# A change to a kernel

A Trainium2 kernel in Tile for eight cores. Each change is traced through the code before it is run; then its result is given, and at the end why.

## The inputs

From the reference program:

~~~python
kernel_name = 'mk_decoder_postln_d1_seqx_r8_a50914'
~~~

The reference program's inputs, by name, type and shape, before any split over the cores:

~~~text
x: bfloat16 [32, 128, 128]
ctx_1024: bfloat16 [32, 128, 128]
L0_attn_W_q: bfloat16 [128, 128]
L0_attn_W_k: bfloat16 [128, 128]
L0_attn_W_v: bfloat16 [128, 128]
L0_attn_W_o: bfloat16 [128, 128]
L0_attn_W_down_kv: bfloat16 [128, 32]
L0_attn_W_up_k: bfloat16 [32, 128]
L0_attn_W_up_v: bfloat16 [32, 128]
L0_xattn_Wv: bfloat16 [128, 128]
L0_xattn_bv: bfloat16 [128]
L0_xattn_Wo: bfloat16 [128, 128]
L0_xattn_bo: bfloat16 [128]
L0_ffn_ln_g: bfloat16 [128]
L0_ffn_ln_b: bfloat16 [128]
L0_ffn_router_w: bfloat16 [128, 8]
L0_ffn_eg: bfloat16 [8, 128]
L0_ffn_eb: bfloat16 [8, 128]
L0_ffn_W1: bfloat16 [8, 128, 512]
L0_ffn_b1: bfloat16 [8, 512]
L0_ffn_W2: bfloat16 [8, 128, 512]
L0_ffn_b2: bfloat16 [8, 512]
L0_ffn_Wo: bfloat16 [8, 512, 128]
L0_ffn_bo: bfloat16 [8, 128]
~~~

## The kernel

This version passes the check below. Parts that the changes do not touch are left out, as marked.

~~~python
import contextlib
import numpy as np
from concourse import mybir, bass, dve_ops
F32 = mybir.dt.float32
BF = mybir.dt.bfloat16
FH = mybir.dt.float16
I32 = mybir.dt.int32
U32 = mybir.dt.uint32
ALU = mybir.AluOpType
AF = mybir.ActivationFunctionType
AX = mybir.AxisListType
ET = mybir.EngineType
NOVT = 4
NOVB = 2 * NOVT
W0, W1_, W2_, W3_, W4, W5, W6, W7, W8, W9, W10 = (0, 0, 0, 0, 0, 0, 0, 0, 0, 0, 0)
def input_shard_spec():
    m = ("core_a", "core_b", "hbm")
    return {"x": (m, None, None), "ctx_1024": (m, None, None)}
def _pack(parts):
    off, cols, o = {}, [], 0
    for n, a in parts:
        a = np.asarray(a)
        full = np.zeros((128, a.shape[1]), a.dtype)
        full[: a.shape[0]] = a
        off[n] = (o, o + a.shape[1])
        cols.append(full)
        o += a.shape[1]
    return off, np.ascontiguousarray(np.concatenate(cols, axis=1))
# ... lines 29 to 77 left out
def kernel(tc, ins, outs):
    nc = tc.nc
    A = lambda n: ins["L0_attn_" + n]
    X = lambda n: ins["L0_xattn_" + n]
    Fi = lambda n: ins["L0_ffn_" + n]
    x, ctx, out = ins["x"], ins["ctx_1024"], outs[0]
    mm = nc.tensor.matmul
    V = nc.vector
    PO = nc.gpsimd
    tt, ts, stt = V.tensor_tensor, V.tensor_scalar, V.scalar_tensor_tensor
    act = nc.scalar.activation
    SC = float(1.0 / np.sqrt(128.0))
    def mmx(out, lhsT, rhs, start, stop, **k):
        mm(out, lhsT=lhsT, rhs=rhs, start=start, stop=stop, skip_group_check=True, **k)
    def bc(ap, shape):
        return ap.to_broadcast(shape)
    def row(ap):
        return ap.rearrange("p (o t) -> p o t", o=1)
    with tc.sbuf_pool(name="sb", bufs=1) as P1, tc.sbuf_pool(name="sb2", bufs=3) as P2, contextlib.ExitStack() as ctx_stack:
        def sb(shape, dt, name):
            return P1.tile(shape, dt, name=name)
        def rot(shape, dt, name):
            return P2.tile(shape, dt, name=name)
# ... lines 101 to 110 left out
        def K(n, r0=0, r1=128):
            t, a, b = ctab[n]
            return t[r0:r1, a:b]
# ... lines 114 to 117 left out
        cols = sb([128, 3], BF, "cols"); rw = sb([128, 8], BF, "rw"); bor = sb([128, 128], BF, "bor")
        eg8 = sb([8, 2, 128], BF, "eg8"); b18 = sb([128, 512], BF, "b18"); b28 = sb([8, 512], BF, "b28"); bo8 = sb([128, 128], BF, "bo8")
        W1 = sb([128, 8, 512], BF, "W1"); W2 = sb([128, 8, 512], BF, "W2"); W3 = sb([128, 8, 4, 128], BF, "W3")
        onesm = sb([128, 128], FH, "onesm"); identh = sb([128, 128], FH, "identh")
        wt = sb([128, 512], FH, "wt")
        V.memset(wt[:], 1.0)
        PO.memset(onesm[:], 1.0)
        PO.affine_select(out=identh[:], in_=onesm[:], pattern=[[-1, 128]], compare_op=ALU.is_equal, fill=0.0, base=0, channel_multiplier=1)
        S, C, G_ = nc.sync.dma_start, nc.scalar.dma_start, PO.dma_start
        S(out=wk[:], in_=A("W_k")[:, :])
        C(out=wv[:], in_=A("W_v")[:, :])
        S(out=xt[:], in_=x.rearrange("b s d -> s b d"))
        C(out=wd[:], in_=A("W_down_kv")[:, :])
        for hl in range(2):
            C(out=wu[32 * hl:32 * hl + 32, 0, :], in_=A("W_up_k")[:, :])
        S(out=wq[:], in_=A("W_q")[:, :])
        S(out=cq[0][0][:], in_=cq[0][1][:, :])
        for hl in range(2):
            G_(out=wu[32 * hl:32 * hl + 32, 1, :], in_=A("W_up_v")[:, :])
        G_(out=wo[:], in_=A("W_o")[:, :])
        G_(out=cq[2][0][:], in_=cq[2][1][:, :])
        G_(out=ct[:], in_=ctx.rearrange("b s d -> s b d"))
        G_(out=cq[1][0][:], in_=cq[1][1][:, :])
        S(out=xwv[:], in_=X("Wv")[:, :])
        S(out=xwo[:], in_=X("Wo")[:, :])
        with nc.allow_non_contiguous_dma("columns"):
            S(out=cols[:, 0:1], in_=X("bv").rearrange("(p o) -> p o", o=1))
            S(out=cols[:, 1:2], in_=Fi("ln_g").rearrange("(p o) -> p o", o=1))
            S(out=cols[:, 2:3], in_=Fi("ln_b").rearrange("(p o) -> p o", o=1))
        V.memset(bor[:], 0.0)
        V.memset(b18[:], 0.0)
        V.memset(bo8[:], 0.0)
        epst = sb([128, 2], F32, "epst")
        V.memset(epst[:, 0:1], 1e-5)
        V.memset(epst[:, 1:2], 1e-10)
        S(out=bor[0:1, :], in_=X("bo").rearrange("(o p) -> o p", o=1))
        S(out=rw[:], in_=Fi("router_w")[:, :])
        S(out=eg8[:, 0, :], in_=Fi("eg")[:, :])
        S(out=eg8[:, 1, :], in_=Fi("eb")[:, :])
        S(out=b18[0:8, :], in_=Fi("b1")[:, :])
        S(out=b28[:], in_=Fi("b2")[:, :])
        S(out=bo8[0:8, :], in_=Fi("bo")[:, :])
        S(out=W1[:], in_=Fi("W1").rearrange("e d h -> d e h"))
        S(out=W2[:], in_=Fi("W2").rearrange("e d h -> d e h"))
        S(out=W3[:].rearrange("p e c d -> p (e c) d"), in_=Fi("Wo").rearrange("e (c p) d -> p (e c) d", p=128))
        stW = [[sb([128, 2, 512], BF, f"stA{k}"), sb([128, 4, 128], BF, f"stB{k}")] for k in range(NOVB)]
        ident = identh[:]
        vx = sb([128, 4, 16, 2, 9], FH, "vx")
        Mp = sb([128, 4, 128], FH, "Mp")
        PO.memset(Mp[:], 0.0)
        for hv in range(2):
            PO.memset(vx[64 * hv:64 * hv + 64, :, :, hv, 8:9], 1.0)
            PO.memset(vx[64 * hv:64 * hv + 64, :, :, 1 - hv, 8:9], 0.0)
        PO_ = ctx_stack.enter_context(tc.psum_pool(name="po", bufs=1))
        PM = ctx_stack.enter_context(tc.psum_pool(name="pm", bufs=1))
        ps_stack = ctx_stack.enter_context(contextlib.ExitStack())
        PP = ps_stack.enter_context(tc.psum_pool(name="ps", bufs=1))
        def psum(shape, dt=F32):
            return PM.tile(shape, dt, name="m", bufs=3)
        late = []
        def sbank(k):
            return late[0].tile([128, 512], F32, name="x", bufs=4) if late else PP.tile([128, 512], F32, name=f"s{k}", bufs=2)
        with tc.manual_schedule():
            def warm(n, dst, start=False, w=None):
                w = w or dst.shape[-1]
                for _ in range(n):
                    mmx(dst[:, 0:w], wt[:, 0:128], wt[:, 0:w], start, False)
            st_ps = psum([128, 256])
            mmx(st_ps[:, 0:128], wk[:], ident, True, False)
            mmx(st_ps[:, 128:256], wv[:], ident, False, True)
            ST = sb([128, 256], BF, "ST")
            V.tensor_copy(out=ST[:], in_=st_ps[:])
            mt_ps = psum([64, 128])
            for i in range(2):
                for hl in range(2):
                    mmx(mt_ps[32 * hl:32 * hl + 32, :], wd[:], ST[:, 128 * i:128 * i + 128], i == 0, i == 1, tile_position=(0, 32 * hl))
            xT_ps = psum([128, 512])
            for b in range(4):
                mmx(xT_ps[:, b * 128:(b + 1) * 128], xt[:, b, :], ident, b == 0, b == 3)
            MT = sb([64, 128], FH, "MT")
# ... lines 198 to 214 left out
            for bh in range(2):
                sl = slice(256 * bh, 256 * bh + 256)
                act(out=kT[:, sl], in_=k_ps[bh][:, 0:256], func=AF.Copy)
                for j in range(4):
                    (V if bh == 0 else PO).tensor_scalar(out=km[:, j, sl], in0=kT[:, sl], scalar1=K("mask")[:, j:j + 1], scalar2=None, op0=ALU.mult)
                if bh == 0:
                    act(out=qx[:, :, :, 0, :], in_=qv, func=AF.Copy)
                    tt(out=qx[:, :, ::-1, 1, :], in0=qv, in1=bc(K("ftab").rearrange("p (o h t) -> p o h t", o=1, h=2), [128, 4, 2, 64]), op=ALU.mult)
            av_ps = psum([128, 128])
            mmx(av_ps[:], MT[:], wu[:, 1, :], True, True)
            act(out=Av[:], in_=av_ps[:], func=AF.Copy)
            WoX = sb([128, 4, 128], FH, "WoX")
            wx_ps = PO_.tile([128, 4, 128], F32, name="o", bufs=1)
# ... lines 228 to 238 left out
            def score_ops(n, k):
                bp, g = units[n]
                s2 = sbank(k)
                ops = []
                for j in range(4):
                    for b in range(2):
                        for h in range(2):
                            bb = 2 * bp + b
                            ops.append((s2[64 * h:64 * h + 64, :].rearrange("p (b j t) -> p b j t", b=2, j=4)[:, b, j, :],
                                        km[32 * g:32 * g + 32, j, bb * 128 + 64 * h:bb * 128 + 64 * h + 64],
                                        qx[32 * g:32 * g + 32, bb, h, k, :], j == 0 and b == 0, j == 3 and b == 1, (32 * g, 64 * h)))
                return s2, ops
            def scores(a, b):
# ... lines 252 to 256 left out
                for o_, l_, r_, st_, sp_, tp in seq:
                    mmx(o_, l_, r_, st_, sp_, tile_position=tp)
                if ob_:
                    sd = rot([128, 512], FH, "sd")
                    tt(out=sd[:].rearrange("p (q t) -> p q t", t=64), in0=sb_[:].rearrange("p (q t) -> p q t", t=64), in1=bc(row(K("dec")), [128, 8, 64]), op=ALU.mult)
                    sds[b] = sd
                if oa:
                    pr = P2.tile([128, 2, 2, 4, 64], FH, name="pr", bufs=4)
# ... lines 265 to 269 left out
            def pv(bp, g, pr, o_ps):
                for b in range(2):
                    for jj in range(2):
                        pair = 2 * g + jj
                        for k in range(2):
                            for hp in range(2):
                                oo = o_ps[64 * hp:64 * hp + 64, b, pair]
                                mmx(oo if k == 0 else oo[:, ::-1, :], pr[:, k, b, 2 * jj + hp, :],
                                    vx[:, 2 * bp + b, 2 * pair + hp].rearrange("p a c -> p (a c)"),
                                    g == 0 and b == 0 and jj == 0 and k == 0, g == 3 and b == 1 and jj == 1 and k == 1, tile_position=(0, 64 * hp))
            z1t, oTt, ont = {}, {}, {}
            def fin_a(bp, o_ps):
                bs = slice(2 * bp, 2 * bp + 2)
                o_v = o_ps[:, 0:288].rearrange("p (b a h d) -> p b a h d", b=2, a=8, h=2)
                V.reciprocal(out=bl[:, bs], in_=o_v[:, :, :, :, 8:9])
                on = rot([128, 32, 8], FH, "on")
                tt(out=on[:], in0=o_v.rearrange("p b a h d -> p (b a h) d")[:, :, 0:8], in1=bc(bl[:, bs].rearrange("p b a h o -> p (b a h) o"), [128, 32, 8]), op=ALU.mult)
                ont[bp] = on
            def fin_z(bp, za, zb):
                z1t[bp] = [za[:, 0:128], zb[:, 0:128] if zb is not None else za[:, 128:256]]
                for b in range(2):
                    mmx(z1t[bp][b], xT[:, (2 * bp + b) * 128:(2 * bp + b + 1) * 128], ident, b == 0 or zb is not None, False)
            def fin_b(bp):
                on = ont[bp]
                oT_ps = psum([128, 2, 128], FH)
                for b in range(2):
                    nc.tensor.transpose(oT_ps[:, b, :], on[:, 16 * b:16 * b + 16].rearrange("p a b -> p (a b)"), ident)
                oT = rot([128, 2, 128], FH, "oT")
                if bp == 0:
                    V.tensor_copy(out=oT[:], in_=oT_ps[:])
                else:
                    act(out=oT[:], in_=oT_ps[:], func=AF.Copy)
                oTt[bp] = oT
            def fin_c(bp):
                z1, oT = z1t[bp], oTt[bp]
                bs = slice(2 * bp, 2 * bp + 2)
                for b in range(2):
                    for hp in range(2):
                        for half in range(2):
                            mmx(z1[b][64 * half:64 * half + 64, :], oT[:, b, 64 * hp:64 * hp + 64], WoX[:, 2 * half + hp, :], False, hp == 1, tile_position=(0, 64 * half))
            def fin_s(bp):
                z1 = z1t[bp]
                bs = slice(2 * bp, 2 * bp + 2)
                s6 = [rot([128, 6], F32, f"bnst{b}") for b in range(2)]
                for b in range(2):
                    V.bn_stats(out=s6[b][:], in_=z1[b])
                for b in range(2):
                    V.bn_aggr(out=mv1[:, 2 * bp + b, :], in_=s6[b][:])
                act(out=lv1[:, bs], in_=mv1[:, bs, 1], func=AF.Ln, bias=epst[:, 0:1])
                act(out=rs1[:, bs], in_=lv1[:, bs], func=AF.Exp, scale=-0.5)
            def fin_d(bp):
                z1 = z1t[bp]
                bs = slice(2 * bp, 2 * bp + 2)
                b0 = 2 * bp
                stt(out=nm1[:, bs], in0=mv1[:, bs, 0], scalar=-1.0, in1=rs1[:, bs], op0=ALU.mult, op1=ALU.mult)
                def on_v(dst, b):
                    ts(out=dst[:, b0 + b, :], in0=z1[b], scalar1=mv1[:, b0 + b, 0:1], scalar2=rs1[:, b0 + b:b0 + b + 1], op0=ALU.subtract, op1=ALU.mult)
                def on_a(dst, b):
                    act(out=dst[:, b0 + b, :], in_=z1[b], func=AF.Identity, scale=rs1[:, b0 + b:b0 + b + 1], bias=nm1[:, b0 + b:b0 + b + 1])
                on = on_v if bp else on_a
                on(x1h, 0)
                on(x1h, 1)
                fx[bp] = on_a
            fx = {}
            def fin_x(bp):
                fx[bp](x1, 0)
                fx[bp](x1, 1)
            bd = sb([128, 4, 32], FH, "bd"); gm = sb([128, 4, 32], F32, "gm"); nmx = sb([128, 4], F32, "nmx")
            pe = sb([128, 4, 32], F32, "pe"); sm = sb([128, 4], F32, "sm"); rsm = sb([128, 4, 1], F32, "rsm")
            o1 = sb([128, 512], FH, "o1")
            def xat_a(bp):
                b0 = 2 * bp
                g_ps = psum([128, 2, 32])
                for b in range(2):
                    for g in range(4):
                        mmx(g_ps[32 * g:32 * g + 32, b, :], x1h[:, b0 + b, 32 * g:32 * g + 32], ct[:, b0 + b, 32 * g:32 * g + 32], b == 0, b == 1, tile_position=(0, 32 * g))
                bs = slice(b0, b0 + 2)
                stt(out=gm[:, bs, :], in0=g_ps[:], scalar=SC, in1=bc(row(K("neg")), [128, 2, 32]), op0=ALU.mult, op1=ALU.add)
                V.tensor_reduce(out=nmx[:, bs], in_=gm[:, bs, :], axis=AX.X, op=ALU.max, negate=True)
            def xat_e(bp):
                b0 = 2 * bp
                for b in range(b0, b0 + 2):
                    act(out=pe[:, b, :], in_=gm[:, b, :], func=AF.Exp, bias=nmx[:, b:b + 1], accum_out=sm[:, b:b + 1])
            def xat_b(bp):
                b0 = 2 * bp
                bs = slice(b0, b0 + 2)
                V.reciprocal(out=rsm[:, bs, 0], in_=sm[:, bs])
                tt(out=bd[:, bs, :], in0=pe[:, bs, :], in1=bc(rsm[:, bs], [128, 2, 32]), op=ALU.mult)
                o1_ps = psum([128, 256])
                for b in range(2):
                    for g in range(4):
                        mmx(o1_ps[32 * g:32 * g + 32, b * 128:(b + 1) * 128], bd[32 * g:32 * g + 32, b0 + b, :],
                            vpT[32 * g:32 * g + 32, (b0 + b) * 128:(b0 + b + 1) * 128], b == 0, b == 1, tile_position=(32 * g, 32 * g))
                o1t[bp] = o1_ps
            o1t = {}
            def xat_c(bp):
                V.tensor_copy(out=o1[:, 256 * bp:256 * bp + 256], in_=o1t[bp][:])
            colf = sb([128, 3], F32, "colf"); rwf = sb([128, 8], F32, "rwf"); GCr = sb([128, 136], F32, "GCr"); rl = sb([128, 8], FH, "rl")
            PO.tensor_copy(out=colf[:], in_=cols[:])
            PO.tensor_copy(out=rwf[:], in_=rw[:])
            PO.tensor_scalar(out=GCr[:, 128:136], in0=rwf[:], scalar1=colf[:, 1:2], scalar2=None, op0=ALU.mult)
            PO.tensor_scalar(out=GCr[:, 0:128], in0=K("cent"), scalar1=colf[:, 1:2], scalar2=None, op0=ALU.mult)
            wT = sb([128, 2, 128], BF, "wT"); cT = sb([128, 512], BF, "cT"); vpT = sb([128, 512], FH, "vpT")
            GC = sb([128, 264], FH, "GC"); brow = sb([128, 8], F32, "brow"); egT = sb([128, 6, 8], F32, "egT"); B2x = sb([128, 8, 4, 128], BF, "B2x")
            rh = GC[:, 128:136]
            gcp = []
            def prep(n):
                if n == 1:
                    wt_ps = psum([128, 2, 128], F32)
                    mmx(wt_ps[:, 0, :], xwv[:], ident, True, True)
                    mmx(wt_ps[:, 1, :], xwo[:], ident, False, True)
                    V.tensor_copy(out=wT[:], in_=wt_ps[:])
                    cT_ps = psum([128, 512], F32)
                    for bb_ in range(4):
                        mmx(cT_ps[:, bb_ * 128:(bb_ + 1) * 128], ct[:, bb_, :], ident, bb_ == 0, bb_ == 3)
                    V.tensor_copy(out=cT[:], in_=cT_ps[:])
                if n == 2:
                    vp_ps = psum([128, 512])
                    mmx(vp_ps[:], wT[:, 0, :], cT[:], True, True)
                    ts(out=vpT[:], in0=vp_ps[:], scalar1=colf[:, 0:1], scalar2=None, op0=ALU.add)
                if n == 3:
                    gc_ps = psum([128, 272])
                    mmx(gc_ps[:, 0:136], K("cent"), GCr[:], True, False)
                    mmx(gc_ps[:, 136:264], bc(cols[:, 2:3], [128, 128]), K("centh"), False, False)
                    mmx(gc_ps[:, 264:272], bc(cols[:, 2:3], [128, 128]), rw[:], False, True)
                    gcp.append(gc_ps)
                if n == 6:
                    gc_ps = gcp[0]
                    V.tensor_copy(out=GC[:], in_=gc_ps[:, 0:264])
                    tt(out=rl[:], in0=gc_ps[:, 128:136], in1=rh, op=ALU.subtract)
                    V.tensor_copy(out=brow[:], in_=gc_ps[:, 264:272])
                if n == 7:
                    eg_ps = psum([128, 6, 8])
                    for w in range(2):
                        mmx(eg_ps[:, w, :], eg8[:, w, :], identh[0:8, 0:8], w == 0, False)
                    for c in range(4):
                        mmx(eg_ps[:, 2 + c, :], b28[:, c * 128:(c + 1) * 128], identh[0:8, 0:8], False, c == 3)
                    V.tensor_copy(out=egT[:], in_=eg_ps[:])
                if n in (4, 5):
                    for e in range(4 * (n - 4), 4 * (n - 4) + 4):
                        PO.tensor_copy(out=B2x[:, e], in_=bc(egT[:, 2:6, e:e + 1], [128, 4, 128]))
            scores(None, 0)
            scores(0, 1)
            ts(out=vx[:, :, :, 1, 0:8], in0=vv, scalar1=K("mAB")[:, 1:2], scalar2=None, op0=ALU.mult)
            scores(1, 2)
            z2s = sb([128, 4, 128], F32, "z2s")
            mv2 = sb([128, 4, 2], F32, "mv2"); lv2 = sb([128, 2, 4], F32, "lv2"); rs3 = sb([128, 4], F32, "rs3"); rs2 = sb([128, 4], F32, "rs2")
            sd3 = sb([128, 4], F32, "sd3"); eq3 = sb([128, 4], F32, "eq3")
            nTh = sb([128, 512], FH, "nTh"); nTl = sb([128, 512], FH, "nTl"); dg = sb([128, 4, 128], FH, "dg")
            vs = sb([128, 4], F32, "vs"); junk = sb([128, 4, 128], FH, "junk"); vt = sb([128, 4], F32, "vt")
            x2 = sb([128, 4, 128], F32, "x2")
            m8 = sb([128, 4, 8], F32, "m8"); i8 = sb([128, 4, 8], U32, "i8"); lg = sb([128, 4, 8], F32, "lg")
            z2, xct, nTt, lgt = {}, {}, {}, {}
            def z_in(bp):
                z2[bp] = sbank(bp) if bp else sbank(0)
                mmx(z2[bp][:, 0:256], K("row0"), bc(row(bor[:]), [128, 2, 128]), True, False)
            def z_a(bp):
                for b in range(2):
                    mmx(z2[bp][:, b * 128:b * 128 + 128], o1[:, (2 * bp + b) * 128:(2 * bp + b + 1) * 128], wT[:, 1, :], False, b == 1)
                tt(out=z2s[:, 2 * bp:2 * bp + 2, :], in0=z2[bp][:, 0:256].rearrange("p (b d) -> p b d", b=2), in1=x1[:, 2 * bp:2 * bp + 2, :], op=ALU.add)
            def z_t(bp):
                nT_ps = psum([128, 256])
                for b in range(2):
                    nc.tensor.transpose(nT_ps[:, b * 128:(b + 1) * 128], z2s[:, 2 * bp + b, :], K("identf"))
                nTt[bp] = nT_ps
            def z_s(bp):
                s6 = [rot([128, 6], F32, f"bnst{b}") for b in range(2)]
                for b in range(2):
                    V.bn_stats(out=s6[b][:], in_=z2s[:, 2 * bp + b, :])
                for b in range(2):
                    V.bn_aggr(out=mv2[:, 2 * bp + b, :], in_=s6[b][:])
            def z_b(bp):
                sl = slice(256 * bp, 256 * bp + 256)
                bs = slice(2 * bp, 2 * bp + 2)
                act(out=nTh[:, sl], in_=nTt[bp][:], func=AF.Copy)
                tt(out=nTl[:, sl], in0=nTt[bp][:], in1=nTh[:, sl], op=ALU.subtract)
                act(out=lv2[:, 0, bs], in_=mv2[:, bs, 1], func=AF.Ln, bias=epst[:, 1:2], scale=1.0 + 1e-5)
                act(out=sd3[:, bs], in_=lv2[:, 0, bs], func=AF.Exp, scale=0.5)
                act(out=rs3[:, bs], in_=lv2[:, 0, bs], func=AF.Exp, scale=-0.5)
                for b in range(2 * bp, 2 * bp + 2):
                    act(out=dg[:, b, :], in_=ident, func=AF.Copy, scale=sd3[:, b:b + 1])
            def z_x2(bp):
                bs = slice(2 * bp, 2 * bp + 2)
                act(out=lv2[:, 1, bs], in_=mv2[:, bs, 1], func=AF.Ln, bias=epst[:, 0:1])
                act(out=rs2[:, bs], in_=lv2[:, 1, bs], func=AF.Exp, scale=-0.5)
                PO.tensor_scalar(out=eq3[:, bs], in0=mv2[:, bs, 1], scalar1=1e-5, scalar2=1e-10, op0=ALU.mult, op1=ALU.add)
                for b in range(2 * bp, 2 * bp + 2):
                    PO.tensor_scalar(out=x2[:, b, :], in0=z2s[:, b, :], scalar1=mv2[:, b, 0:1], scalar2=rs2[:, b:b + 1], op0=ALU.subtract, op1=ALU.mult)
            def z_b2(bp):
                lg_ps = psum([128, 2, 8])
                lgt[bp] = lg_ps
                xct[bp] = sbank(bp)
                xc_ps = xct[bp][:, 0:256].rearrange("p (b d) -> p b d", b=2)
                for b in range(2):
                    nh = nTh[:, (2 * bp + b) * 128:(2 * bp + b + 1) * 128]
                    mmx(lg_ps[:, b, :], nh, rh, b == 0, False)
                    mmx(lg_ps[:, b, :], nh, rl[:], False, False)
                    mmx(xc_ps[:, b, :], nh, GC[:, 0:128], b == 0, False)
                for b in range(2):
                    mmx(lg_ps[:, b, :], nTl[:, (2 * bp + b) * 128:(2 * bp + b + 1) * 128], rh, False, b == 1)
            def z_b3(bp):
                xc_ps = xct[bp][:, 0:256].rearrange("p (b d) -> p b d", b=2)
                for b in range(2):
                    mmx(xc_ps[:, b, :], dg[:, 2 * bp + b, :], GC[:, 136:264], False, b == 1)
            def z_c(bp):
                xc_ps = xct[bp][:, 0:256].rearrange("p (b d) -> p b d", b=2)
                for b in range(2 * bp, 2 * bp + 2):
                    act(out=junk[:, b, :], in_=xc_ps[:, b % 2, :], func=AF.Square, accum_out=vs[:, b:b + 1])
            def z_r(bp):
                for b in range(2):
                    bb = 2 * bp + b
                    stt(out=lg[:, bb, :], in0=lgt[bp][:, b, :], scalar=rs3[:, bb:bb + 1], in1=brow[:], op0=ALU.mult, op1=ALU.add)
                for b in range(2 * bp, 2 * bp + 2):
                    V.max(out=m8[:, b, :], in_=lg[:, b, :])
                for b in range(2 * bp, 2 * bp + 2):
                    V.max_index(out=i8[:, b, :], in_max=m8[:, b, :], in_values=lg[:, b, :])
            def acc_init(bp, js=range(4)):
                for j in js:
                    for b in (2 * bp, 2 * bp + 1):
                        mmx(acc[32 * b:32 * b + 32, j, :], K("identf")[:, j::4], x2[:, b, :], j == 0, False, tile_position=(0, 32 * b))
            for n in range(8):
                bp, g = units[n]
                if n < 5:
                    scores(n + 2, n + 3)
                if g == 0:
                    o_ps = sbank(0) if bp else PO_.tile([128, 512], F32, name="o", bufs=1)
                    o_v = o_ps[:, 0:288].rearrange("p (b a h d) -> p b a h d", b=2, a=8, h=2)
                pv(bp, g, prs[n], o_v)
                if n == 0:
                    prep(1)
                if n == 1:
                    prep(2)
                if n == 2:
                    prep(7)
                    prep(4)
                    prep(5)
                if n == 3:
                    fin_a(0, o_ps)
                if n == 4:
                    scores(7, 8)
                    fin_z(0, PO_.tile([128, 512], F32, name="o", bufs=1), None)
                    fin_b(0)
                if n == 7:
                    fin_a(1, o_ps)
                    fin_c(0)
            fin_z(1,sbank(0),sbank(1))
            fin_b(1)
            fin_s(0)
            prep(3)
            prep(6)
            fin_d(0)
            fin_c(1)
            fin_s(1)
            xat_a(0)
            z_in(0)
            xat_e(0)
            fin_d(1)
            xat_b(0)
            fin_x(0)
            xat_a(1)
            xat_e(1)
            xat_c(0)
            z_a(0)
            fin_x(1)
            xat_b(1)
            z_t(0)
            z_in(1)
            xat_c(1)
            z_s(0)
            z_a(1)
            z_b(0)
            z_x2(0)
            z_b2(0)
            z_t(1)
            z_s(1)
            z_b3(0)
            z_r(0)
            z_b(1)
            z_c(0)
            z_b2(1)
            z_b3(1)
            acc = PO_.tile([128, 4, 128], F32, name="o", bufs=1)
            acc_init(0, (0, 1))
            z_r(1)
            z_c(1)
            dl = sb([128, 4], F32, "dl"); ex = sb([128, 4], F32, "ex")
            idf = sb([128, 4, 2], F32, "idf")
            oh = sb([128, 4, 2, 8], FH, "oh")
            def top2():
                V.tensor_copy(out=idf[:], in_=i8[:, :, 0:2])
                tt(out=dl[:], in0=m8[:, :, 1], in1=m8[:, :, 0], op=ALU.subtract)
                tt(out=oh[:].rearrange("p a b c -> p (a b) c"), in0=bc(row(K("iota8")), [128, 8, 8]),
                   in1=bc(idf[:].rearrange("p a (b o) -> p (a b) o", o=1), [128, 8, 8]), op=ALU.is_equal)
            def top2b():
                act(out=ex[:], in_=dl[:], func=AF.Exp)
            top2()
            top2b()
            z_x2(1)
            M = sb([128, 4, 8], FH, "M")
            tt(out=M[:], in0=oh[:, :, 0, :], in1=oh[:, :, 1, :], op=ALU.add)
            R_b = psum([128, 512])
            R_ps = R_b[:, 0:40].rearrange("p (a b) -> p a b", b=8)
            mmx(R_ps[:, 0:4, :].rearrange("p j e -> p (j e)"), K("tri"), M[:].rearrange("p j e -> p (j e)"), True, False)
            for j in range(3):
                mmx(R_ps[:, j + 1:4, :], K("ones"), bc(M[:, j:j + 1, :], [128, 3 - j, 8]), False, False)
            V.tensor_copy(out=Mp[:, :, 0:8], in_=M[:])
            for j in range(4):
                mmx(R_ps[:, 4, 0:1], Mp[:, j], K("ones")[:, 0:1], False, j == 3)
            acc_init(0, (2, 3))
            warm(7, sbank(0), True, 128)
            e1 = sb([128, 4], F32, "e1"); g12 = sb([128, 4, 2], F32, "g12"); r4 = sb([128, 4], F32, "r4")
            lv4 = sb([128, 4], F32, "lv4"); dum = sb([128, 4], F32, "dum")
            xh = sb([128, 4, 128], BF, "xh")
            g12h = sb([128, 4, 2], FH, "g12h")
            ge = sb([128, 4, 2, 8], FH, "ge"); gate = sb([128, 4, 8], FH, "gate")
            def gates_lead():
                stt(out=vt[:], in0=vs[:], scalar=1.0 / 128, in1=eq3[:], op0=ALU.mult, op1=ALU.add)
                act(out=lv4[:], in_=vt[:], func=AF.Ln)
                act(out=r4[:], in_=lv4[:], func=AF.Exp, scale=-0.5)
                act(out=dum[:, 0:1], in_=r4[:, 3:4], func=AF.Silu)
            def scale_x():
                for bp in range(2):
                    tt(out=xh[:, 2 * bp:2 * bp + 2, :], in0=xct[bp][:, 0:256].rearrange("p (b d) -> p b d", b=2), in1=bc(r4[:, 2 * bp:2 * bp + 2].rearrange("p (b o) -> p b o", o=1), [128, 2, 128]), op=ALU.mult)
            def gates_mid():
                ts(out=e1[:], in0=ex[:], scalar1=1.0, scalar2=None, op0=ALU.add)
                V.reciprocal(out=g12[:, :, 0], in_=e1[:])
                tt(out=g12[:, :, 1], in0=g12[:, :, 0], in1=ex[:], op=ALU.mult)
            def gates_tail():
                tt(out=ge[:].rearrange("p a b c -> p (a b) c"), in0=oh[:].rearrange("p a b c -> p (a b) c"),
                   in1=bc(g12[:].rearrange("p a (b o) -> p (a b) o", o=1), [128, 8, 8]), op=ALU.mult)
                V.tensor_copy(out=g12h[:], in_=g12[:])
                tt(out=gate[:], in0=ge[:, :, 0, :], in1=ge[:, :, 1, :], op=ALU.add)
            gates_lead()
            R = sb([128, 4, 8], F32, "R")
            sv = sb([128, 4, 8], F32, "sv")
            stt(out=sv[:], in0=R_ps[:, 0:4, :], scalar=1.0, in1=M[:], op0=ALU.add, op1=ALU.mult)
            cnt = sb([128, 1], F32, "cnt")
            V.tensor_copy(out=cnt[:], in_=R_ps[:, 4, 0:1])
            V.tensor_copy(out=R[:], in_=R_ps[:, 0:4, :])
            Pst = sb([128, 8, 4, 128], FH, "Pst")
            def build_p(e, eng):
                for j in range(4):
                    eng.tensor_scalar(out=Pst[:, e, j, :], in0=K("iota"), scalar1=sv[:, j, e:e + 1], scalar2=None, op0=ALU.is_equal)
            nb6 = sb([128, 6], F32, "nb6"); nov = sb([128, 1], FH, "nov"); novf = sb([128, 1], F32, "novf")
            ob = sb([128, 1], F32, "ob"); oe = sb([128, 1], F32, "oe"); obh = sb([128, 1], FH, "obh")
# ... lines 615 to 626 left out
            PQ = ctx_stack.enter_context(tc.psum_pool(name="pq", bufs=1))
            def psx(shape, dt=F32):
                return PQ.tile(shape, dt, name="x", bufs=4)
            gates_tail()
            def ob_mm():
                ob_ps = psum([128, 40])
                mmx(ob_ps[:, 0:1], K("tri8"), nov[:], True, True)
                V.tensor_copy(out=ob[:], in_=ob_ps[:, 0:1])
                V.tensor_copy(out=obh[:], in_=ob_ps[:, 0:1])
                tt(out=oe[:], in0=ob[:], in1=novf[:], op=ALU.add)
            build_p(2, PO)
            def overflow_a():
                ts(out=B1[:], in0=K("kio"), scalar1=oe[:], scalar2=None, op0=ALU.is_lt)
                stt(out=B[:], in0=K("kio"), scalar=ob[:], in1=B1[:], op0=ALU.is_ge, op1=ALU.mult)
                eb_ps = psum([128, 64])
                mmx(eb_ps[:, 16:24], bc(obh[0:8], [8, 128]), identh[0:8, 0:8], True, False)
                mmx(eb_ps[0:1, 0:NOVB], K("pid8"), B[:], False, True)
                ebt.append(eb_ps)
            ebt = []
            def overflow_b():
                V.tensor_copy(out=eid[:], in_=ebt[0][0:1, 0:NOVB])
                ts(out=obb[:], in0=ebt[0][:, 16:24], scalar1=64.0, scalar2=-127.0, op0=ALU.mult, op1=ALU.add)
                _, evs = nc.values_load_multi_w_load_instructions(eid[0:1, 0:NOVB], engines=[ET.SP], min_val=0, max_val=7)
                for k in range(NOVB):
                    ev = evs[k]
                    S(out=stW[k][0][:, 0, :], in_=Fi("W1")[bass.ds(ev, 1)].rearrange("o d h -> d (o h)"))
                    S(out=stW[k][0][:, 1, :], in_=Fi("W2")[bass.ds(ev, 1)].rearrange("o d h -> d (o h)"))
                    S(out=stW[k][1][:], in_=Fi("Wo")[bass.ds(ev, 1)].rearrange("o (c p) d -> p (o c) d", p=128))
            def flag_a():
                rr = bl[:].rearrange("p a b c d -> p (a b c d)")
                PO.tensor_scalar(out=gd1[:], in0=rr, scalar1=1.2e-7, scalar2=None, op0=ALU.is_ge)
                PO.tensor_scalar(out=gd2[:], in0=rr, scalar1=4.0, scalar2=None, op0=ALU.is_le)
                PO.tensor_tensor(out=gd2[:], in0=gd2[:], in1=gd1[:], op=ALU.mult)
                PO.tensor_scalar(out=gdo[:], in0=oe[:], scalar1=float(NOVB) + 0.5, scalar2=None, op0=ALU.is_lt)
            def flag_b():
                V.tensor_reduce(out=gdm[:], in_=gd2[:], axis=AX.X, op=ALU.min)
                ts(out=bad[:], in0=gdm[:], scalar1=gdo[:], scalar2=0.5, op0=ALU.mult, op1=ALU.is_lt)
            def flag_c():
                bad_ps = psum([128, 64])
                mmx(bad_ps[0:1, 0:1], bad[:], K("ones")[:, 0:1], True, True)
                V.tensor_copy(out=badi[:], in_=bad_ps[0:1, 0:1])
# ... lines 668 to 672 left out
            def overflow_slots():
                tt(out=t1[:], in0=R[:], in1=bc(row(obb[:]), [128, 4, 8]), op=ALU.add)
                stt(out=t2[:], in0=R[:], scalar=127.5, in1=t1[:], op0=ALU.is_gt, op1=ALU.mult)
                for c in range(2):
                    tt(out=t3[:, :, c, :], in0=oh[:, :, c, :], in1=t2[:], op=ALU.mult)
                V.tensor_reduce(out=os_[:].rearrange("p a b -> p (a b)"), in_=t3[:].rearrange("p a b c -> p (a b) c"), axis=AX.X, op=ALU.add)
                PO.tensor_copy(out=Bx[:], in_=bc(B[:].rearrange("p (k o) -> p k o", o=1), [128, NOVB, 64]))
            def overflow_params():
                eo_ps = psum([128, 6, NOVB])
                for w in range(2):
                    mmx(eo_ps[:, w, :], eg8[:, w, :], B[0:8, :], w == 0, False)
                for c in range(4):
                    mmx(eo_ps[:, 2 + c, :], b28[:, c * 128:(c + 1) * 128], B[0:8, :], False, c == 3)
                V.tensor_copy(out=egO[:], in_=eo_ps[:])
                for i in range(NOVT):
                    for hf in range(2):
                        PO.tensor_copy(out=B2o[:, i, :, 64 * hf:64 * hf + 64], in_=bc(egO[:, 2:6, 2 * i + hf:2 * i + hf + 1], [128, 4, 64]))
            def overflow_p(j):
                for c in range(2):
                    ts(out=Pov[c][:, j, :], in0=K("iov"), scalar1=os_[:, j, c:c + 1], scalar2=None, op0=ALU.is_equal)
                PO.tensor_tensor(out=Pov[2][:, j, :], in0=Pov[0][:, j, :], in1=Pov[1][:, j, :], op=ALU.add)
            NS = 64 * NOVB
            Pov = [sb([128, 4, NS], FH, f"Pov{c}") for c in range(3)]
            NT = 8 + NOVT
            st = [dict() for _ in range(NT)]
            def Pj(t, j):
                return Pst[:, t, j, :] if t < 8 else Pov[2][:, j, (t - 8) * 128:(t - 7) * 128]
            def gather(t):
                i = t - 8
                xg = psum([128, 132])
                for j in range(4):
                    mmx(xg[:, 0:128], xh[:, j, :], Pj(t, j), j == 0, False)
                st[t]["xg"] = xg
            def gather_e(t):
                i = t - 8
                xg = st[t]["xg"]
                xe = rot([128, 128], BF, "xe")
                if t < 8:
                    act(out=xe[:], in_=xg[:, 0:128], func=AF.Identity, scale=egT[:, 0, t:t + 1], bias=egT[:, 1, t:t + 1])
                else:
                    for hf in range(2):
                        k = 2 * i + hf
                        act(out=xe[:, 64 * hf:64 * hf + 64], in_=xg[:, 64 * hf:64 * hf + 64], func=AF.Identity, scale=egO[:, 0, k:k + 1], bias=egO[:, 1, k:k + 1])
                st[t]["xe"] = xe
            def gather_g(t):
                i = t - 8
                xg = st[t]["xg"]
                for j in range(4):
                    if t < 8:
                        mmx(xg[:, 128:129], Pj(t, j), gate[:, j, t:t + 1], False, j == 3)
                    else:
                        for c in range(2):
                            mmx(xg[:, 128:129], Pov[c][:, j, i * 128:(i + 1) * 128], g12h[:, j, c:c + 1], False, j == 3 and c == 1)
            def gather_s(t):
                xg = st[t]["xg"]
                gs = rot([128, 1], F32, "gs")
                act(out=gs[:], in_=xg[:, 128:129], func=AF.Copy)
                st[t]["gs"] = gs
            def scat(t):
                pt = psum([128, 4, 128], FH)
                for j in range(4):
                    nc.tensor.transpose(pt[:, j, :], Pj(t, j), ident)
                st[t]["pt"] = pt
            def g_op(t):
                G = P2.tile([128, 4, 128], FH, name="G", bufs=4)
                act(out=G[:], in_=st[t]["pt"][:], func=AF.Copy, scale=st[t]["gs"][:])
                st[t]["G"] = G
            def w_mm(t, w):
                i = t - 8
                xe = st[t]["xe"]
                if w == 1:
                    st[t]["sel"] = bc(K("id8")[:, t:t + 1], [128, 128]) if t < 8 else Bx[:, 2 * i:2 * i + 2].rearrange("p a b -> p (a b)")
                xx, sel = psx([128, 512]), st[t]["sel"]
                st[t][f"x{w}"] = xx
                for c in range(4):
                    cs = slice(c * 128, c * 128 + 128)
                    if w == 0:
                        mmx(xx[:, cs], b18[:, cs], sel, c == 0, False)
                    if t < 8:
                        mmx(xx[:, cs], (W1, W2)[w][:, t, cs], xe[:], w == 1 and c == 0, c == 3)
                    else:
                        for hf in range(2):
                            mmx(xx[:, c * 128 + 64 * hf:c * 128 + 64 * hf + 64], stW[2 * i + hf][0][:, w, cs], xe[:, 64 * hf:64 * hf + 64], w == 1 and c == 0 and hf == 0, c == 3 and hf == 1)
            def parts(t):
                return (slice(0, 256), slice(256, 512)) if t == NT - 1 else (slice(0, 512),)
            def u_op(t):
                u = rot([128, 512], FH, "u")
                b2 = (B2x[:, t] if t < 8 else B2o[:, t - 8]).rearrange("p a b -> p (a b)")
                for q in parts(t):
                    V.custom_op(dve_ops.TENSOR_ADD_SAT, out=u[:, q], in0=st[t]["x1"][:, q], in1=b2[:, q], s0=20.0, s1=-20.0)
                st[t]["u"] = u
            def s_op(t):
                sl_ = rot([128, 512], FH, "s")
                for q in parts(t):
                    act(out=sl_[:, q], in_=st[t]["u"][:, q], func=AF.Silu)
                st[t]["s"] = sl_
            def h_op(t):
                h = rot([128, 4, 128], FH, "h")
                for q in parts(t):
                    V.custom_op(dve_ops.TENSOR_MUL_SAT, out=h[:].rearrange("p a b -> p (a b)")[:, q], in0=st[t]["x0"][:, q], in1=st[t]["s"][:, q], s0=1e4, s1=-1e4)
                st[t]["h"] = h
            def wo_mm(t):
                i = t - 8
                h = st[t]["h"]
                y = psum([128, 128])
                mmx(y[:], st[t]["sel"], bo8[:], True, False)
                for c in range(4):
                    if t < 8:
                        mmx(y[:], h[:, c, :], W3[:, t, c, :], False, c == 3)
                    else:
                        for hf in range(2):
                            mmx(y[64 * hf:64 * hf + 64, :], h[:, c, 64 * hf:64 * hf + 64], stW[2 * i + hf][1][:, c, :], False, c == 3, tile_position=(0, 64 * hf))
                ys = rot([128, 128], FH, "ys")
                ts(out=ys[:], in0=y[:], scalar1=1e4, scalar2=-1e4, op0=ALU.min, op1=ALU.max)
                st[t]["ys"] = ys
            def comb(t):
                for j in range(4):
                    mmx(acc[:, j, :], st[t]["G"][:].rearrange("p b (i j) -> p j b i", j=4)[:, j], st[t]["ys"][:], False, t == NT - 1 and j == 3)
# ... lines 791 to 851 left out
            with tc.If(flag > 0, preferred_fallthrough_block=False):
                with tc.sbuf_pool(name="slow", bufs=1) as P4:
                    def sl4(shape, dt, name):
                        return P4.tile(shape, dt, name=name)
# ... lines 856 to 865 left out
                    for b in range(4):
                        onb = sl4([128, 16, 8], FH, "onb")
                        for g in range(4):
                            s_ps = sbank(0)
                            for j in range(4):
                                for h in range(2):
                                    mmx(s_ps[64 * h:64 * h + 64, j * 128:j * 128 + 128], qx[32 * g:32 * g + 32, b, h, 0, :], km[32 * g:32 * g + 32, j, b * 128:b * 128 + 128],
                                        j == 0, j == 3, tile_position=(32 * g, 64 * h))
                            sd4 = sl4([128, 4, 128], F32, "sd4"); pr4 = sl4([128, 4, 128], F32, "pr4"); ph4 = sl4([128, 4, 128], FH, "ph4")
                            mx4 = sl4([128, 4], F32, "mx4"); l4 = sl4([128, 4], F32, "l4"); r4_ = sl4([128, 4, 1], F32, "r4_")
                            stt(out=sd4[:], in0=s_ps[:].rearrange("p (j t) -> p j t", j=4), scalar=SC, in1=bc(row(dd[:]), [128, 4, 128]), op0=ALU.mult, op1=ALU.mult)
                            V.tensor_reduce(out=mx4[:], in_=sd4[:], axis=AX.X, op=ALU.max, negate=True)
                            for j in range(4):
                                act(out=pr4[:, j, :], in_=sd4[:, j, :], func=AF.Exp, bias=mx4[:, j:j + 1], accum_out=l4[:, j:j + 1])
                            V.reciprocal(out=r4_[:, :, 0], in_=l4[:])
                            tt(out=ph4[:], in0=pr4[:], in1=bc(r4_[:], [128, 4, 128]), op=ALU.mult)
                            pT = psum([128, 4, 128], FH)
                            for j in range(4):
                                nc.tensor.transpose(pT[:, j, :], ph4[:, j, :], ident)
                            pTs = sl4([128, 4, 128], FH, "pTs")
                            act(out=pTs[:], in_=pT[:], func=AF.Copy)
                            o4 = psum([128, 4, 8])
                            for j in range(4):
                                mmx(o4[:, j, :], pTs[:, j, :], va[:, b, 4 * g + j, 0:8], j == 0, j == 3)
                            V.tensor_copy(out=onb[:, 4 * g:4 * g + 4, :], in_=o4[:])
                        oT_ps = psum([128, 128], FH)
                        nc.tensor.transpose(oT_ps[:], onb[:].rearrange("p a b -> p (a b)"), ident)
                        oT4 = sl4([128, 128], FH, "oT4")
                        act(out=oT4[:], in_=oT_ps[:], func=AF.Copy)
                        z4 = psum([128, 128])
                        mmx(z4[:], xT[:, b * 128:b * 128 + 128], ident, True, False)
                        mmx(z4[:], oT4[:], wo[:], False, True)
                        s6 = rot([128, 6], F32, "bnst0")
                        V.bn_stats(out=s6[:], in_=z4[:])
                        V.bn_aggr(out=mv1[:, b, :], in_=s6[:])
                        act(out=lv1[:, b:b + 1], in_=mv1[:, b, 1:2], func=AF.Ln, bias=epst[:, 0:1])
                        act(out=rs1[:, b:b + 1], in_=lv1[:, b:b + 1], func=AF.Exp, scale=-0.5)
                        ts(out=x1[:, b, :], in0=z4[:], scalar1=mv1[:, b, 0:1], scalar2=rs1[:, b:b + 1], op0=ALU.subtract, op1=ALU.mult)
                        V.tensor_copy(out=x1h[:, b, :], in_=x1[:, b, :])
                    for bp in range(2):
                        xat_a(bp)
                        xat_e(bp)
                        xat_b(bp)
                        xat_c(bp)
                        z_in(bp)
                        z_a(bp)
                        z_t(bp)
                        z_s(bp)
                        z_b(bp)
                        z_x2(bp)
                        z_b2(bp)
                        z_b3(bp)
                        z_c(bp)
                        z_r(bp)
                    top2()
                    top2b()
                    gates_lead()
                    gates_mid()
                    scale_x()
                    gates_tail()
                    for e in range(8):
                        sel = bc(K("id8")[:, e:e + 1], [128, 128])
                        for b in range(4):
                            xg = psum([128, 128])
                            mmx(xg[:], xh[:, b, :], ident, True, True)
                            xe4 = sl4([128, 128], BF, "xe4")
                            act(out=xe4[:], in_=xg[:], func=AF.Identity, scale=egT[:, 0, e:e + 1], bias=egT[:, 1, e:e + 1])
                            xx = [sbank(0), sbank(1)]
                            for c in range(4):
                                cs = slice(c * 128, c * 128 + 128)
                                mmx(xx[0][:, cs], b18[:, cs], sel, c == 0, False)
                                mmx(xx[0][:, cs], W1[:, e, cs], xe4[:], False, c == 3)
                                mmx(xx[1][:, cs], W2[:, e, cs], xe4[:], c == 0, c == 3)
                            u4 = sl4([128, 512], FH, "u4"); s4 = sl4([128, 512], FH, "s4"); h4 = sl4([128, 512], FH, "h4")
                            V.custom_op(dve_ops.TENSOR_ADD_SAT, out=u4[:], in0=xx[1][:], in1=B2x[:, e].rearrange("p a b -> p (a b)"), s0=20.0, s1=-20.0)
                            act(out=s4[:], in_=u4[:], func=AF.Silu)
                            V.custom_op(dve_ops.TENSOR_MUL_SAT, out=h4[:], in0=xx[0][:], in1=s4[:], s0=1e4, s1=-1e4)
                            y4 = psum([128, 128])
                            mmx(y4[:], sel, bo8[:], True, False)
                            for c in range(4):
                                mmx(y4[:], h4[:, c * 128:c * 128 + 128], W3[:, e, c, :], False, c == 3)
                            ys4 = sl4([128, 128], F32, "ys4"); gt4 = sl4([128, 1], F32, "gt4")
                            ts(out=ys4[:], in0=y4[:], scalar1=1e4, scalar2=-1e4, op0=ALU.min, op1=ALU.max)
                            V.tensor_copy(out=gt4[:], in_=gate[:, b, e:e + 1])
                            stt(out=x2[:, b, :], in0=ys4[:], scalar=gt4[:], in1=x2[:, b, :], op0=ALU.mult, op1=ALU.add)
                    acc_init(0)
# ... lines 952 to 958 left out
            def ln_b(i):
                for b in (2 * i, 2 * i + 1):
                    V.bn_stats(out=s6[b][:], in_=acc[:, b, :])
            def ln_s(i):
                for b in (2 * i, 2 * i + 1):
                    V.bn_aggr(out=mv5[:, b, :], in_=s6[b][:])
                act(out=sd5[:, 2 * i:2 * i + 2], in_=mv5[:, 2 * i:2 * i + 2, 1], func=AF.Sqrt, bias=epst[:, 0:1])
            def ln_r(i):
                V.reciprocal(out=rs5[:, 2 * i:2 * i + 2], in_=sd5[:, 2 * i:2 * i + 2])
            def ln_n(i):
                for b in (2 * i, 2 * i + 1):
                    ts(out=mine[i][:, b % 2, :], in0=acc[:, b, :], scalar1=mv5[:, b, 0:1], scalar2=rs5[:, b:b + 1], op0=ALU.subtract, op1=ALU.mult)
# ... lines 971 to 986 left out
~~~

## The check

Each version is built for the chip and then run in the instruction-level simulator with its race detector on. The run must end, and the outputs must be finite and agree with the reference within bounds. A version can fail by a data race, a semaphore race, a deadlock, NaN or inf, wrong values, a read of memory that it has not written, or a refusal by the build. The simulator fills memory that was never written with NaN and refuses most reads of bytes that still belong to an earlier tile. Tile gives a tile its slot at its first write; tiles of one tag take their slots in the order in which the code first writes them, while other ready work may be reordered; a deadlock over slots is found when the kernel is built.

## Change 1, to the kernel above

~~~diff
--- before.py
+++ after.py
@@ -154,7 +154,8 @@
         S(out=rw[:], in_=Fi("router_w")[:, :])
         S(out=eg8[:, 0, :], in_=Fi("eg")[:, :])
         S(out=eg8[:, 1, :], in_=Fi("eb")[:, :])
-        S(out=b18[0:8, :], in_=Fi("b1")[:, :])
+        for q in range(4):
+            S(out=b18[32 * q:32 * q + 8, 128 * q:128 * q + 128], in_=Fi("b1")[:, 128 * q:128 * q + 128])
         S(out=b28[:], in_=Fi("b2")[:, :])
         S(out=bo8[0:8, :], in_=Fi("bo")[:, :])
         S(out=W1[:], in_=Fi("W1").rearrange("e d h -> d e h"))
@@ -572,7 +573,7 @@
             mmx(R_ps[:, 0:4, :].rearrange("p j e -> p (j e)"), K("tri"), M[:].rearrange("p j e -> p (j e)"), True, False)
             for j in range(3):
                 mmx(R_ps[:, j + 1:4, :], K("ones"), bc(M[:, j:j + 1, :], [128, 3 - j, 8]), False, False)
-            V.tensor_copy(out=Mp[:, :, 0:8], in_=M[:])
+            V.tensor_copy(out=Mp[:].rearrange("p j (q e) -> p j q e", q=4)[:, :, :, 0:8], in_=bc(M[:].rearrange("p j (o e) -> p j o e", o=1), [128, 4, 4, 8]))
             for j in range(4):
                 mmx(R_ps[:, 4, 0:1], Mp[:, j], K("ones")[:, 0:1], False, j == 3)
             acc_init(0, (2, 3))
@@ -744,10 +745,12 @@
                     st[t]["sel"] = bc(K("id8")[:, t:t + 1], [128, 128]) if t < 8 else Bx[:, 2 * i:2 * i + 2].rearrange("p a b -> p (a b)")
                 xx, sel = psx([128, 512]), st[t]["sel"]
                 st[t][f"x{w}"] = xx
+                if w == 0:
+                    for c in range(4):
+                        cs = slice(c * 128, c * 128 + 128)
+                        mmx(xx[:, cs], b18[32 * c:32 * c + 32, cs], sel[32 * c:32 * c + 32], c == 0, False, tile_position=(32 * c, 0))
                 for c in range(4):
                     cs = slice(c * 128, c * 128 + 128)
-                    if w == 0:
-                        mmx(xx[:, cs], b18[:, cs], sel, c == 0, False)
                     if t < 8:
                         mmx(xx[:, cs], (W1, W2)[w][:, t, cs], xe[:], w == 1 and c == 0, c == 3)
                     else:
~~~

### Trace

1. The hunks, in order.
 - Load of `b18`: one DMA to rows 0:8 becomes four. DMA q fills rows 32q to 32q+7, columns 128q to 128q+127.
 - `Mp`: the copy of `M` into columns 0:8 becomes a broadcast copy into columns 32q to 32q+7, for q = 0..3.
 - `w_mm`, w == 0: the bias matmuls leave the chunk loop and go first. They contract 32 rows each, at `tile_position=(32 * c, 0)`, into `xx`, tag "x" of pool `pq`, [128, 512] F32, which is 2048 bytes per partition, one whole bank.

2. Does every byte of `b18` that is read have a writer? `V.memset(b18[:], 0.0)` covers 128 x 512 before the DMAs. The four destinations are disjoint: rows 0-7 by columns 0-127, 32-39 by 128-255, 64-71 by 256-383, 96-103 by 384-511. Tile orders each DMA after the memset by overlap. The source slices cover all 512 columns of `b1`. This is sound.

3. Is the new `Mp` view legal? Row j of 128 splits into q=4, e=32, and 0:8 of the 32 gives [128, 4, 4, 8]. The source is `M` viewed [128, 4, 1, 8], broadcast to the same shape. A source step of 0 is a read only. The other columns keep the zeros of `PO.memset(Mp[:], 0.0)`. After the four matmuls of `Mp[:, j]` with ones, partition 32q+e of `R_ps[:, 4, 0:1]` holds expert e's count, where formerly only 0..7 held one. Nothing here is unwritten.

4. What consumes those counts? `cnt` feeds the left-out lines 615 to 626, then `tri8`, `kio` and `pid8`. `pid8` contracts over all of `B[:]`. Whether `tri8`, `pid8` and `id8` have entries at rows 32q+e depends on the left-out `_consts`. The diff does not alter them, but their contents are not printed, so this stays open and is not counted as a finding.

5. Do the operands of the new matmuls agree in partitions? For c = 2, `b18[64:96, 256:384]` is the stationary operand at partition 64, `sel[64:96]` is the moving one at partition 64, and the row position is 64. Output `xx[:, 256:384]` starts at partition 0, column position 0. The stationary operand has 128 columns, so each output takes 128 partitions. `sel` is set at w == 1 and is read at w == 0 through `st[t]["sel"]`, as before, so the call order is unchanged. Sizes and positions are legal.

6. Do the accumulation bits work out? c = 0 has start True and clears the bank over four quadrants; c = 1, 2, 3 with start False find clear bits in their columns and overwrite. The later weight matmuls have `w == 1 and c == 0` False at w == 0, so they add. In issue order the flags are right.

7. Can the four writes meet in time? For t = 0: c = 0 runs on rows 0-31 of the array, c = 1 on 32-63, c = 2 on 64-95, c = 3 on 96-127, back to back with nothing between. The Trainium skill's TensorE page says matmuls in distinct row groups run concurrently, starts about 4 ns apart, while each streams 128 columns. All four write partitions 0-127 of one bank, so all four quadrants are shared; disjoint columns do not help.

8. Does anything hold them apart? The skill's PSUM page says different row tiles may not access one bank at the same time, that software must synchronise them, and that two such writes in one bank x quadrant raise a collision. Tile gives two TensorE instructions queue order only, and in-order start and end does not stop the overlap. No semaphore wait for matmul c and no other engine stands between c and c + 1. The removed form had `b18[:, cs]` over all 128 rows, hence no row tiles. The pair is unordered.

9. Is this unlike the row tiles already printed? In `xat_b` position (32g, 32g) sends row tile g to quadrant g, so two row tiles never share a quadrant. In `pv` and `fin_c` the row position is 0. In `score_ops` one bank takes one g. The new code alone puts several row tiles on one quadrant. It does so in every `w_mm(t, 0)`, t = 0 to 11.

10. Remaining place: the slow branch still reads `b18[:, cs]` with the full `sel`. Its 128-row contraction has no row tiles, and its value depends on `id8`, which is left out.

11. Weighing: the collision of c = 0 with c = 1 at the first `w_mm(t, 0)` follows from printed lines on every schedule. Wrong values from constants that are not replicated are possible but unseen, and would show only at the output comparison. The forecast is a PSUM bank conflict between row tiles in `xx`.

Verdict before the run: it fails with a data race (chance of passing: 15 in 100).

### Result

The version failed with a data race.

~~~text
concourse.bass_interp.WorkerRaceCondition: Worker process crashed during simulation: 1 (exit code 1), 2 (exit code 1), 3 (exit code 1), 4 (exit code 1), 5 (exit code 1), 6 (exit code 1), 7 (exit code 1), 8 (exit code 1)
Worker 1 raised bass_rust.PsumBankConflict: PSUM bank conflict (core 0): PE WRITE(x_1161) and the earlier PE WRITE(x_1161) both use PSUM bank 6, partitions 0-31, and nothing orders them: the earlier instruction is PE instruction #1113 and engine PE is only synchronized with PE instructions through #1069. PSUM collision: two Tensor Engine matmuls from different row tiles (stationary operands at SBUF partitions 0 and 32, tiling mode 32x128) write the same PSUM bank quadrant (partitions 0-127 and 0-127) without ordering. The PE array runs different row tiles of one tiling mode concurrently; on tr [cut]
Prior Instruction I-1162 :  PE Matmult out=[dt.float32@x_1161_set:[[512, 128], [1, 128]]] in=[dt.float16@cl16_103_set+1152:[[1801, 32], [0, 128]], dt.bfloat16@b18_118_set:[[512, 32], [1, 128]]] start_tensor_calc=True stop_tensor_calc=False tile_size=(32, 128) tile_position=(0, 0) ldweights=False  layer=timed_kernel
Current Instruction I-1163 :  PE Matmult out=[dt.float32@x_1161_set+128:[[512, 128], [1, 128]]] in=[dt.float16@cl16_103_set+58784:[[1801, 32], [0, 128]], dt.bfloat16@b18_118_set+16512:[[512, 32], [1, 128]]] start_tensor_calc=False stop_tensor_calc=False tile_size=(32, 128) tile_position=(32, 0) ldweights=False  layer=timed_kernel
Prior Instruction Traceback:
File "kernel.py", line 817, in kernel
w_mm(t - 1, 0)
File "kernel.py", line 751, in w_mm
mmx(xx[:, cs], b18[32 * c:32 * c + 32, cs], sel[32 * c:32 * c + 32], c == 0, False, tile_position=(32 * c, 0))
File "kernel.py", line 91, in mmx
mm(out, lhsT=lhsT, rhs=rhs, start=start, stop=stop, skip_grou
~~~

## Trying a fix

Steps 7 and 8 found this. The message's I-1162 and I-1163 are c = 0 and c = 1 of `w_mm(t - 1, 0)`, stationary partitions 0 and 32, both writing partitions 0-127 of bank 6. A repair must give each output quadrant one row tile, as step 9's `xat_b` does.

~~~diff
--- before.py
+++ after.py
@@ -156,5 +156,5 @@
         S(out=eg8[:, 1, :], in_=Fi("eb")[:, :])
         for q in range(4):
-            S(out=b18[32 * q:32 * q + 8, 128 * q:128 * q + 128], in_=Fi("b1")[:, 128 * q:128 * q + 128])
+            S(out=b18[32 * q:32 * q + 8, :].rearrange("p (c k) -> p c k", c=4)[:, :, 32 * q:32 * q + 32], in_=Fi("b1").rearrange("e (c k) -> e c k", c=4)[:, :, 32 * q:32 * q + 32])
         S(out=b28[:], in_=Fi("b2")[:, :])
         S(out=bo8[0:8, :], in_=Fi("bo")[:, :])
@@ -749,5 +749,6 @@
                     for c in range(4):
                         cs = slice(c * 128, c * 128 + 128)
-                        mmx(xx[:, cs], b18[32 * c:32 * c + 32, cs], sel[32 * c:32 * c + 32], c == 0, False, tile_position=(32 * c, 0))
+                        for q in range(4):
+                            mmx(xx[32 * q:32 * q + 32, cs], b18[32 * q:32 * q + 32, c * 128 + 32 * q:c * 128 + 32 * q + 32], sel[32 * q:32 * q + 32], c == 0, False, tile_position=(32 * q, 32 * q))
                 for c in range(4):
                     cs = slice(c * 128, c * 128 + 128)
~~~

Row tile q now writes only quadrant q, sixteen small matmuls instead of four; c == 0 starts each quadrant once. The four loads still cover 512 columns in disjoint places, so the slow branch's 128-row sum stays whole. No space is added. Two risks remain: the full-height weight matmuls that follow in the same bank change tiling mode, and the left-out constants must suit the rows 32q+e, which is likely. Neither outweighs the cure. Chance of passing: 77 in 100.

The patched version passed the check.

The run met no bank conflict and the outputs agree; it was not run on a chip. The patch cures the fault: each row tile keeps its own quadrant, with no wait added. The change's 32-row contraction, leading loop and `Mp` copy stay. The four loads keep their rows, but each now fills 32 columns of every 128-column chunk. The four matmuls with 128 stationary columns become sixteen with 32. The try's "must" was too strict: waits that order the row tiles, or the old full-height contraction, would also keep them apart. The try guessed at the left-out constants, and the pass does not show whether the slow branch ran.

## Why change 1 failed

The deciding rule is in the Trainium skill's PSUM page: matmuls of different row tiles of one tiling mode must not write one bank and quadrant at the same time, and software has to order them. Queue order on the Tensor engine does not do so.

Before the change, `mmx(xx[:, cs], b18[:, cs], sel, c == 0, False)` contracted all 128 rows, so `w_mm` had no row tiles.

A chip would likely be harmed too (not run): the PSUM page measured error 1004 for such writes at four or more fp32 columns, and these have 128.

The trace in hindsight. The forecast was right. Steps 7 and 8 decided it, and they hold. Recounted: `NT = 8 + NOVT` is 12, so t = 0 to 11 holds, and in `xat_b` row tile g does write only quadrant g. That the first failing call is t = 0 is likely; the message prints only `w_mm(t - 1, 0)`. Step 4 rested on left-out lines and counted no fault from them. The failing run stopped before it could show whether `tri8`, `pid8` and `id8` suit the replicated rows. The patched version keeps that layout and passed, which fits suitable constants but does not print them.

To carry over. When matmuls contract fewer than 128 rows at different row positions, check whether they write the same PSUM bank and quadrant without a wait between them: disjoint columns and queue order on the Tensor engine do not keep them apart.
